# A change to a kernel

A Trainium2 kernel in raw Bass. Each change is traced through the code before it is run; then its result is given, and at the end why.

## The inputs

The reference program's inputs, by name, type and shape:

~~~text
L0_attn_x: float32 [2, 2048, 256]
L0_attn_Wq: float32 [256, 256]
L0_attn_bq: float32 [256]
L0_attn_Wk: float32 [256, 256]
L0_attn_bk: float32 [256]
L0_attn_Wv: float32 [256, 256]
L0_attn_bv: float32 [256]
L0_attn_Wo: float32 [256, 256]
L0_attn_bo: float32 [256]
L0_ffn_w1: float32 [8, 256, 128]
L0_ffn_b1: float32 [8, 128]
L0_ffn_w2: float32 [8, 128, 256]
L0_ffn_b2: float32 [8, 256]
L0_ffn_centroids: float32 [8, 256]
L0_ffn_w_route: float32 [8, 256]
L0_c: float32 [2, 256]
L0_wmod: float32 [256, 1536]
~~~

## The kernel

This version passes the check below. Parts that the changes do not touch are left out, as marked.

~~~python
import math
import concourse.bass as bass
from concourse import mybir
from contextlib import ExitStack
F32 = mybir.dt.float32
F32R = mybir.dt.float32r
ALU = mybir.AluOpType
ACT = mybir.ActivationFunctionType
AXX = mybir.AxisListType.X
P = 128
LN_EPS = 1e-5
DEN_EPS = 1e-6
NORM_EPS2 = 1e-24
GATE_MIN = 0.25
class Unit:
    def __init__(self, it, h, n_units, per_batch):
        self.it, self.h, self.n_units, self.per_batch = it, h, n_units, per_batch
    def plus(self, d):
        k = self.h + d
        return Unit(self.it + k // 2 if k // 2 else self.it, k % 2, self.n_units, self.per_batch)
    def __bool__(self):
        return not isinstance(self.it, int) or 0 <= 2 * self.it + self.h < self.n_units
    def nth(self, i):
        return isinstance(self.it, int) and 2 * self.it + self.h == i
    def count(self, n=1, c=0):
        return self.it * (2 * n) + (self.h * n + c)
    def tile(self, t):
        return self.it * 4 + (2 * self.h + t)
    def batch(self):
        return self.it // (self.per_batch // 2)
def wait(eng, sem, value):
    if isinstance(value, int) and value <= 0:
# ... lines 33 to 42 stand in the diff
    S, E = x.shape
    B = cT.shape[1]
    NE, _, HID = w1.shape
    NC = E // P
    NT = S // P
    NU = NT // 2
    UPB = NU // B
# ... lines 50 to 54 left out
    with ctx:
        def sb(name, shape, dt=F32):
            return ctx.enter_context(nc.sbuf_tensor(name, shape, dt))
        def skip(name, n_bytes):
            sb(name, [P, n_bytes // 4])
        def sem(name):
            return ctx.enter_context(nc.semaphore(name))
        def unit(u):
            return Unit(u // 2, u % 2, NU, UPB)
# ... lines 64 to 71 left out
        x_sb = sb("x_sb", [P, NT, E])
        q_sb = sb("q_sb", [P, NT, E])
        ident = sb("ident", [P, P])
        ones_r = sb("ones_r", [P, P], F32R)
        ones_f = ones_r[:, :].bitcast(F32)
# ... lines 77 to 86 left out
        early = sb("early", [P, NC * 6 * E])
        wmod_sb = early[:, :].rearrange("p (c n) -> p c n", c=NC)
        qz = early[:, 0:2 * E].rearrange("p (t e) -> p t e", t=2)
        wv_sb = early[:, 2 * E:4 * E].rearrange("p (c n) -> p c n", c=NC)
        kv_b = early[:, 4 * E:5 * E].rearrange("p (c n) -> p c n", c=NC)
# ... lines 92 to 99 stand in the diff
        mod_row = sb("mod_row", [P, B, 5, E])
        hid_pair = sb("hid_pair", [P, 2, NP * 4 * P], F32R)
# ... lines 102 to 130 stand in the diff
        w2_raw = w_raw[:, NE:2 * NE, :]
# ... lines 132 to 136 left out
        b2_r = sb("b2_r", [P, E], F32R)
# ... lines 138 to 142 left out
        SLOTS = 4
# ... lines 144 to 149 left out
        nat = sb("nat", [P, SLOTS, 2, E])
        nat_e = sb("nat_e", [P, 2, E])
        tr_f = sb("tr_f", [P, 2, NC, 2 * P])
        skip("ahead_of_tr", 192)
        tr_hi = sb("tr_hi", [P, 3, NC, 2 * P], F32R)
        tr_lo = sb("tr_lo", [P, 3, NC, 2 * P], F32R)
# ... lines 156 to 162 stand in the diff
        z = sb("z", [P, 2, NH])
# ... lines 164 to 173 left out
        gT_f = sb("gT_f", [4 * NE, 2, 2 * P])
        gT_r = sb("gT_r", [P, 2, 2 * P], F32R)
        bank = [ctx.enter_context(nc.psum_tensor(f"bank{i}", [P, 512], F32)) for i in range(8)]
# ... lines 177 to 182 stand in the diff
        scratch = bank[1][:, 2 * P + 8 * NE:]
        logit, second_of, g_sel = (
            scratch[:, 2 * i * NE:2 * (i + 1) * NE].rearrange("p (t e) -> p t e", t=2) for i in range(3))
        d_c = sem("d_c"); d_wmod = [sem(f"d_wmod{k}") for k in range(3)]; d_qk = [sem(f"d_qk{c}") for c in range(NC)]
# ... lines 187 to 199 left out
        w_hi_done = sem("w_hi_done"); w_hi_end = sem("w_hi_end"); w_ready = sem("w_ready")
# ... lines 201 to 211 stand in the diff
        e_st = sem("e_st"); e_stats = sem("e_stats"); e_eps = sem("e_eps"); e_pow = sem("e_pow")
# ... lines 213 to 223 left out
        def wait_alone(eng, met, on, value):
            wait(eng, on, value)
            if not isinstance(value, int):
                eng.sem_inc(met, 1)
# ... lines 228 to 233 left out
        def gated(p):
# ... lines 235 to 242 stand in the diff
            return any(u.nth(j) for j in range(2, 5))
        def weight_rows(i, part):
            if isinstance(i, int) and i >= NE:
                return w2_parts[part][:, i - NE:i - NE + 1, :]
            return w1_parts[part][:, bass.ds(i, 1), :]
        def slot_of(u):
            return u.count() % SLOTS
        def rstd_call(u):
# ... lines 251 to 261 stand in the diff
            return bank[1] if u.nth(0) else bank[0]
# ... lines 263 to 269 left out
        def _(sp):
# ... lines 271 to 276 left out
            def load_wmod(k):
                cols_k = slice(k * 2 * E, (k + 1) * 2 * E)
                sp.dma_start(wmod_sb[:, :, cols_k], wmod_chunks[:, :, cols_k]).then_inc(d_wmod[k], 16)
            load_x(0, 0)
            load_wmod(0)
            for c in range(NC):
# ... lines 283 to 288 stand in the diff
            load_x(1, 1)
            sp.dma_start(w1_raw[:, 0, :, :], w1[:, 0:P, :].rearrange("e p j -> p e j")).then_inc(d_w, 16)
# ... lines 291 to 299 stand in the diff
            sp.dma_start(mod_row[:, :, 4, :], mod_dram[:, 4, :].partition_broadcast(P)).then_inc(bo_got, 16)
            sp.wait_ge(modrow_step, 5)
            for g, k in enumerate(MOD_ROWS):
                sp.dma_start(mod_dram[:, k, :], mod_of[32 * g:32 * g + B, :]).then_inc(mod_put, 16)
# ... lines 304 to 309 stand in the diff
                             x_sb[:, bass.ds(u.tile(0), 2), :]).then_inc(y_out[u.h], 16)
            def put_gates(u):
                wait(sp, e_gT, u.count(1, 1))
                sp.dma_start(g_dram[u.h, :, :], gT_f[0:NE, u.h, :]).then_inc(g_put, 16)
# ... lines 314 to 336 left out
        def _(pool):
            gp = nc.gpsimd
# ... lines 339 to 348 left out
            pool.wait_ge(const_step, 4)
# ... lines 350 to 356 stand in the diff
                if not eps_made:
                    gp.tensor_scalar(neg_mean[:, of, :], mv[:, of, :, 0], -1.0, None, ALU.mult)
                    gp.tensor_scalar(var_eps[:, of, :], mv[:, of, :, 1], LN_EPS, None, ALU.add).then_inc(eps, 1)
                wait(pool, eps, made)
                gp.tensor_tensor(rstd[:, of, :], var_eps[:, of, :], halves, ALU.pow).then_inc(power, 1)
                wait(pool, power, made)
                gp.tensor_tensor(neg_mr[:, of, :], neg_mean[:, of, :], rstd[:, of, :], ALU.mult).then_inc(done, 1)
            def rstd_a(u, n=1):
                wait(pool, a_stats, u.count(1, n))
                wait(pool, a_xn, u.count(1, n - SLOTS))
# ... lines 367 to 390 stand in the diff
                gp.tensor_tensor(xt, xt, of_batch(mod_row[:, :, 4, :], u.batch()).to_broadcast([P, 2, E]), ALU.add)\
                  .then_inc(a_bo, 1)
            def step_a(u):
                if u.nth(UPB + 6):
# ... lines 395 to 406 stand in the diff
                    make_prod(unit(0))
# ... lines 408 to 513 left out
            for u in range(1, NU):
                step_a(unit(u))
                if u == UPB - 2:
# ... lines 517 to 536 stand in the diff
            ac.activation(bqk_r[0:1, :], bqk_raw[0:1, :], ACT.Copy).then_inc(bqk_ready, 1)
            def normalise(u):
# ... lines 539 to 546 stand in the diff
                wait(act, a_tp, u.count(1, 1))
                if u.plus(-2):
                    wait(act, a_lo, lo_calls(u.plus(-2)))
                tp = bank[5][:, :].rearrange(chunks, c=NC)
                for c in range(NC):
# ... lines 552 to 561 stand in the diff
            def negative_part(u, t):
                wait(act, a_qk, u.count(2, t + 1))
                ac.activation(e_sb[:, t, :], bank[2 + t][:, :], ACT.Relu, scale=-1.0).then_inc(a_neg, 1)
            def exp_qk(u, t):
                wait(act, a_neg, u.count(2, t + 1))
                ac.activation(e_sb[:, t, :], e_sb[:, t, :], ACT.Exp, scale=-1.0).then_inc(a_exp, 1)
            def keep_ksum_kv():
                act.wait_ge(f_ksum, B)
# ... lines 570 to 583 stand in the diff
            def hi_o(u):
# ... lines 585 to 605 left out
            def square(u):
                wait(act, e_h, u.count(1, 1))
                wait(act, e_rn, u.count(1, -1))
                for t in range(2):
                    ac.activation(xn[:, t, :], nat_e[:, t, :], ACT.Square,
                                  accum_out=h_n2[:, u.h, t:t + 1]).then_inc(e_sq, 1)
# ... lines 612 to 624 stand in the diff
                    hi_e(unit(0))
# ... lines 626 to 629 left out
                if u.nth(UPB + 6):
# ... lines 631 to 636 stand in the diff
                    cast_weights(u.count(1, 1))
# ... lines 638 to 647 left out
            for c, (tp_done, hf, hi) in enumerate(((a_tp_first, a_hf_first, a_hi_first), (a_tp, a_hf, a_hi))):
                act.wait_ge(tp_done, 1)
                ac.activation(tr_f[:, 0, c, :], bank[5 + c][:, 0:2 * P], ACT.Identity,
                              bias=mod_col[:, c, 0:1], scale=mod_col[:, 2 + c, 0:1]).then_inc(hf, 1)
# ... lines 652 to 657 stand in the diff
                    ac.activation(b2_t, b2_raw, ACT.Copy).then_inc(b2_split, 1)
                    act.wait_ge(warm_done, 1)
                else:
                    rows = slice(32 * (part - 1), 32 * (part - 1) + NE)
# ... lines 662 to 678 left out
            def step_e(u):
# ... lines 680 to 683 left out
# ... lines 684 to 690 stand in the diff
# ... lines 691 to 726 left out
        def _(pe):
            te = nc.tensor
            def mm3(out_ap, l_hi, l_lo, r_hi, r_lo, start, stop, shared=False):
                te.matmul(out_ap, l_hi, r_hi, start=start, stop=False, skip_group_check=shared)
                te.matmul(out_ap, l_hi, r_lo, start=False, stop=False, skip_group_check=shared)
                return te.matmul(out_ap, l_lo, r_hi, start=False, stop=stop, skip_group_check=shared)
# ... lines 733 to 739 left out
            def tp_first():
                pe.wait_ge(a_xn, 1)
                for c, done in enumerate((a_tp_first, a_tp)):
                    for t in range(2):
                        last = te.transpose(bank[5 + c][:, t * P:(t + 1) * P], nat[:, 0, t, c * P:(c + 1) * P], ident[:, :])
# ... lines 745 to 756 stand in the diff
                    if u.nth(0) and t == 0:
                        pe.wait_ge(a_hi if c else a_hi_first, 1)
                        pe.wait_ge(qk_ready, c + 1)
                        for w in (wqk_hi, wqk_lo):
                            te.matmul(bank[2][:, :], tr_hi[:, 0, c, 0:P], w[:, c, :], start=(c == 0 and w is wqk_hi), stop=False)
# ... lines 762 to 769 stand in the diff
                te.matmul(bank[2 + t][:, :], ones_r[:, :], bqk_r[:, :], start=False, stop=True).then_inc(a_qk, 1)
# ... lines 771 to 776 stand in the diff
                                         k_sb[:, u.h, t, :], start=(first_of_batch and t == 0 and c == 0),
# ... lines 778 to 790 stand in the diff
                    attend(unit(1))
# ... lines 792 to 797 stand in the diff
# ... lines 798 to 808 left out
                if u.plus(-1):
# ... lines 810 to 817 stand in the diff
                for c in range(NC):
                    last = te.matmul(bank[0][:, k * B:(k + 1) * B], wmod_sb[:, c, k * P:(k + 1) * P],
                                     c_silu[:, c, :], start=(c == 0), stop=(c == NC - 1))
# ... lines 821 to 833 stand in the diff
# ... lines 834 to 837 left out
            def sum_centroids():
                pe.wait_ge(cent_sq_ready, 1)
                pe.wait_ge(modcol_ready, 1)
                for c in range(NC):
                    last = te.matmul(bank[0][:, 0:NE], ones_f, cent_sq[:, c, :], start=(c == 0), stop=(c == NC - 1))
# ... lines 843 to 853 stand in the diff
# ... lines 854 to 863 left out
            def attend(u):
# ... lines 865 to 870 left out
                for t in range(2):
                    tok = slice(t * P, (t + 1) * P)
                    to = bank[0][:, t * E:(t + 1) * E]
# ... lines 874 to 882 left out
            def route(u):
# ... lines 884 to 891 left out
            def first(u, p):
# ... lines 893 to 897 left out
                if u.nth(0) and p == 0:
# ... lines 899 to 905 stand in the diff
                    for c in range(NC):
                        last = mm3(to, w1_hi[:, c, e, :], w1_lo[:, c, e, :], tr_hi[:, h, c, :], tr_lo[:, h, c, :],
                                   c == 0, c == NC - 1)
                last.then_inc(e_f1, 1)
            def second(u, p):
# ... lines 911 to 918 left out
                for t in range(2):
                    tok = slice(t * P, (t + 1) * P)
                    to = sums(u, t)
# ... lines 922 to 999 left out
        def _(dve):
# ... lines 1001 to 1029 left out
            def split_a(u):
                h = u.h
# ... lines 1032 to 1037 stand in the diff
            dve.wait_ge(c_exp_ready, 1)
            ve.tensor_scalar(c_den[:, :, :], c_exp[:, :, :], 1.0, None, ALU.add).then_inc(silu_step, 1)
            ve.bn_stats(stats[:, 0, 1, :], x_sb[:, 1, :]).then_inc(a_st, 1)
# ... lines 1041 to 1055 left out
            stats_a(u0.plus(1))
# ... lines 1057 to 1062 stand in the diff
            dve.wait_ge(d_small, 16 * N_SMALL)
            TT(cent_sq[:, :, :], route_raw[:, :, 0:NE], route_raw[:, :, 0:NE], ALU.mult).then_inc(cent_sq_ready, 1)
# ... lines 1065 to 1083 left out
            def mod_rows_read():
                dve.wait_ge(modrow_done, 1)
                ve.tensor_scalar(gate_sign, gates, 0.0, 2.0, ALU.is_ge, ALU.mult).then_inc(modrow_step, 1)
                for g in (2, 3):
                    rows = slice(32 * g, 32 * g + B)
# ... lines 1089 to 1098 left out
            def bias_o():
                dve.wait_ge(modrow_step, 5)
                TT(ga_bo, bo_raw, mod_of[0:B, :], ALU.mult).then_inc(bo_ready, 1)
            def feature_map(u, t):
                h = u.h
# ... lines 1104 to 1150 stand in the diff
                by_chunk = product[:, :].rearrange(chunks, c=NC)
                TT(by_chunk, by_chunk, mod_row[:, b:b + 1, 0, :].to_broadcast([P, NC, E]), ALU.mult).then_inc(f_m_read, 1)
# ... lines 1153 to 1259 left out
            def step_e(u):
# ... lines 1261 to 1303 left out
                if u and not at_end(u):
# ... lines 1305 to 1314 stand in the diff
            def ahead_of_norm(u):
# ... lines 1316 to 1318 left out
            def step_a(u):
# ... lines 1320 to 1323 left out
                if any(u.nth(j) for j in range(UPB + 5, UPB + 8)):
# ... lines 1325 to 1336 stand in the diff
                    add_attention(unit(1))
# ... lines 1338 to 1348 stand in the diff
                if u.nth(UPB + 4):
# ... lines 1350 to 1356 left out
                    modulate_e(unit(0))
# ... lines 1358 to 1365 stand in the diff
                    mod_rows_clip()
# ... lines 1367 to 1381 left out
def kernel(**inputs):
# ... lines 1383 to 1386 left out
    B, S, E = a["attn_x"].shape
    route = np.concatenate([a["ffn_centroids"].T, a["ffn_w_route"].T], axis=1)
# ... lines 1389 to 1396 stand in the diff
        "b2": np.concatenate([a["ffn_b2"], a["ffn_b2"]]),
        "cT": a["c"].T,
# ... lines 1399 to 1410 left out
~~~

## The check

Each version is built for the chip and then run in the instruction-level simulator with its race detector on. The run must end, and the outputs must be finite and agree with the reference within bounds. A version can fail by a data race, a semaphore race, a deadlock, NaN or inf, wrong values, a read of memory that it has not written, or a refusal by the build. The simulator fills memory that was never written with NaN and refuses most reads of bytes that still belong to an earlier tile. The race detector takes semaphore waits and drains, with what follows from them, as order. Queue order serves between TensorE's matmuls and transposes, except in the row-tile case below; on another engine it does not order a compute instruction's write after an earlier compute instruction's read, whatever the distance. It also counts as data races, when nothing orders them, two engines on one PSUM bank and 32-partition quadrant, reads included; two matmuls from different row tiles of one tiling mode into one bank and quadrant; and two Pool instructions in which different Q7 cores both read or both write the same 16 partitions, the cores being counted from each operand's start partition. A wait on an engine's compute instruction covers its earlier compute instructions. Most reads of SBUF or PSUM bytes last written under another tensor's name are refused, padding included.

## Change 1, to the kernel above

~~~diff
--- before.py
+++ after.py
@@ -33,10 +33,10 @@
         return
     eng.wait_ge(sem, value)
 HALVES = (0, 64)
-WARM = (24, 6)
+WARM = 24
 N_SMALL = 3
 MOD_ROWS = (0, 3, 1, 2)
-IN_HALVES = 8
+PLAIN = 3
 SINGLE_POWERS = 8
 BO_STEPS = (6, 8, 8, 10, 14, 15)
 def adaln_block(nc, x, wqkvT, rows, cols, woT, w1, w2, b2, cT, wmod, out):
@@ -92,8 +92,9 @@
         kv_m = early[:, 5 * E:6 * E].rearrange("p (c n) -> p c n", c=NC)
         n_prod = 2 * NH * (D + 1)
         prod = early[:, 6 * E:6 * E + n_prod].rearrange("p (k d) -> p k d", d=D + 1)
-        xk_sb = early[:, 6 * E + n_prod:6 * E + n_prod + NC * NC * (P + B)].rearrange(
-            "p (c k n) -> p c k n", c=NC, k=NC)
+        xk_sb = early[:, 6 * E + n_prod:6 * E + n_prod + NC * E].rearrange("p (c n) -> p c n", c=NC)
+        last_scaled_row = early[:, 0:2 * E]
+        wv_first = early[:, 4 * E:6 * E].rearrange("p (c n) -> p c n", c=NC)
         Z_AHEAD = 5
         z_ahead = early[:, 11 * E - Z_AHEAD * 2 * NH:11 * E].rearrange("p (u t h) -> p u t h", u=Z_AHEAD, t=2)
         mod_col = sb("mod_col", [P, 4, B])
@@ -102,29 +103,30 @@
         hid_hi, hid_lo = (hid_pair[:, i, :].rearrange("p (s j n) -> p s j n", s=NP, j=2) for i in range(2))
         setup_r = hid_pair[:, :, :].rearrange("p i n -> p (i n)")
         n_qk = NC * 2 * E
-        wqk_hi, wqk_lo = (setup_r[:, i * n_qk:(i + 1) * n_qk].rearrange("p (c n) -> p c n", c=NC) for i in range(2))
-        wqk_raw = q_sb[:, 0:NC * 2, :].rearrange("p (c k) e -> p c (k e)", c=NC)
+        wqk_parts = [setup_r[:, i * n_qk:(i + 1) * n_qk].rearrange("p (c n) -> p c n", c=NC) for i in range(4)]
+        wqk_hi, wqk_lo = wqk_parts[0:2]
+        fold_parts = [wqk_parts[2:4], wqk_parts[0:2]]
+        wqk_raw = q_sb[:, 12:12 + NC * 2, :].rearrange("p (c k) e -> p c (k e)", c=NC)
         m_hi = sb("m_hi", [P, B, NC, E], F32R)
         m_lo = sb("m_lo", [P, B, NC, E], F32R)
         skip("ahead_of_qz", 64)
         qz_hi = sb("qz_hi", [P, NC, E], F32R)
         qz_lo = sb("qz_lo", [P, NC, E], F32R)
         hid_g = sb("hid_g", [P, 2, 2, 2 * P])
-        k_sum = hid_g
+        last_row = hid_g[:, :, :, :].rearrange("p s j n -> p (s j n)")[:, 0:3 * E]
         g_bc = sb("g_bc", [P, NP, 2, 2 * P])
         setup_f = g_bc[:, :, :, :].rearrange("p s j n -> p (s j n)")
         bqk_raw, bo_raw = setup_f[0:33, 0:2 * E], setup_f[0:B, 2 * E:3 * E]
         b2_raw = setup_f[0:NE, 3 * E:4 * E]
         mod_of = setup_f[:, 4 * E:5 * E]
-        bqk_t = setup_r[0:33, 2 * n_qk:2 * n_qk + 2 * E]
-        b2_t = setup_r[0:NE, 2 * n_qk + 2 * E:2 * n_qk + 3 * E]
+        b2_t = setup_f[0:NE, 5 * E:6 * E].bitcast(F32R)
+        bqk_t = setup_f[0:33, 6 * E:8 * E].bitcast(F32R)
         gate_sign, gate_abs, gate_size = (q_sb[0:64, 8 + k, :] for k in range(3))
         skip("ahead_of_bqk", 128)
         bqk_r = sb("bqk_r", [P, 2 * E], F32R)
         cols_sb = sb("cols_sb", [P, NC * 2 * NE + NC + NE])
         route_raw = cols_sb[:, 0:NC * 2 * NE].rearrange("p (c n) -> p c n", c=NC)
-        bv_sb = cols_sb[:, NC * 2 * NE:NC * 2 * NE + NC]
-        b1_sb = cols_sb[:, NC * 2 * NE + NC:]
+        b1_sb = cols_sb[:, NC * 2 * NE:NC * 2 * NE + NE]
         wo_sb = sb("wo_sb", [P, NC, E])
         w_raw = q_sb[:, NT - 2 * NE:NT, :]
         w1_raw = w_raw[:, 0:NE, :].rearrange("p (c g) (k j) -> p c (g k) j", c=NC, k=E // HID)
@@ -156,7 +158,7 @@
         e_sb = sb("e_sb", [P, 2, 2 * E])
         k_sb = sb("k_sb", [P, 2, 2, E])
         y_g = k_sb[:, 1, :, :]
-        bv_all = sb("bv_all", [P, NC, B])
+        last_scale = sb("last_scale", [P, NC * B])
         ksum_row = sb("ksum_row", [P, B, E])
         ga_bo = ksum_row[0:B, 0, :]
         den = sb("den", [P, 2, NH])
@@ -177,6 +179,9 @@
         chunks = "p (c n) -> p c n"
         mod_dram = nc.dram_tensor("mod_dram", (B, 5, E), F32, kind="Internal").ap()
         g_dram = nc.dram_tensor("g_dram", (2, NE, 2 * P), F32, kind="Internal").ap()
+        folded = [q_sb[:, 4:4 + NC * 2, :].rearrange("p (c k) e -> p c (k e)", c=NC), tr_f.rearrange("p h c n -> p h (c n)")]
+        c_sum = nat_e[0:B, :, :].rearrange("p t e -> p (t e)")
+        cv_sum, bv_raw = gT_f[0:B, 0, :], gT_f[0:B, 1, :]
         xn = bank[7][:, :].rearrange("p (t e) -> p t e", t=2)
         lgT = bank[1][0:4 * NE, 0:2 * P]
         lg = bank[1][:, 2 * P:2 * P + 8 * NE].rearrange("p (t k) -> p t k", t=2)
@@ -201,11 +206,16 @@
         a_bo = sem("a_bo")
         bqk_step = sem("bqk_step"); qk_hi_end = sem("qk_hi_end"); bqk_ready = sem("bqk_ready")
         a_st = sem("a_st"); a_eps = sem("a_eps"); a_stats = sem("a_stats"); a_pow = sem("a_pow"); a_rstd = sem("a_rstd")
+        a_one = sem("a_one"); d_last = sem("d_last"); d_bv = sem("d_bv")
+        c_made = sem("c_made"); c_kept = sem("c_kept"); scale_made = sem("scale_made")
+        scale_kept = sem("scale_kept"); row_scaled = sem("row_scaled"); folded_made = sem("folded_made")
+        fold_hi = sem("fold_hi"); fold_lo = sem("fold_lo"); d_fold = [sem(f"d_fold{b}") for b in range(B)]
+        cv_made = sem("cv_made"); cv_kept = sem("cv_kept"); v_row = sem("v_row"); v_folded = sem("v_folded"); d_vfold = sem("d_vfold")
         a_tp_first = sem("a_tp_first"); a_hf_first = sem("a_hf_first"); a_hi_first = sem("a_hi_first")
-        a_xn = sem("a_xn"); a_tp = sem("a_tp"); a_hf = sem("a_hf"); a_hi = sem("a_hi"); a_hi_end = sem("a_hi_end"); a_lo = sem("a_lo")
+        a_xn = sem("a_xn"); a_tp = sem("a_tp"); a_hf = sem("a_hf"); a_hi = sem("a_hi"); a_lo = sem("a_lo")
         a_qk = sem("a_qk"); a_exp = sem("a_exp"); a_neg = sem("a_neg")
-        a_fm = sem("a_fm"); a_kst = sem("a_kst"); a_kv = sem("a_kv"); f_acc = sem("f_acc"); f_shift = sem("f_shift"); f_kvt = sem("f_kvt"); f_bv = sem("f_bv")
-        f_ksum = sem("f_ksum"); f_ksrow = sem("f_ksrow"); f_step = sem("f_step"); f_kvm = sem("f_kvm")
+        a_fm = sem("a_fm"); a_kv = sem("a_kv"); f_acc = sem("f_acc"); f_kvt = sem("f_kvt")
+        f_ksum = sem("f_ksum"); f_ksrow = sem("f_ksrow"); f_kvm = sem("f_kvm")
         f_m = sem("f_m"); f_m_hi = sem("f_m_hi"); f_m_read = sem("f_m_read"); f_ready = sem("f_ready")
         o_prod = sem("o_prod"); o_den = sem("o_den"); o_z = sem("o_z"); o_qz = sem("o_qz"); o_tp = sem("o_tp")
         o_hi = sem("o_hi"); o_lo = sem("o_lo"); o_y = sem("o_y"); o_x1 = sem("o_x1")
@@ -235,8 +245,10 @@
             return bank[2 + p][:, :] if p == NP - 1 else hid_g[:, p % 2, :, :].rearrange("p j n -> p (j n)")
         def sums(u, t):
             return bank[7 * t][:, 0:E] if u.nth(NU - 1) else bank[6][:, t * E:(t + 1) * E]
-        def cast_late(u):
-            return any(u.nth(j) for j in range(UPB + 1, NU))
+        def plain(u):
+            return any(u.nth(j) for j in range(PLAIN))
+        def weights_of(u):
+            return wqk_parts[0:2] if plain(u) else fold_parts[u.batch()]
         def weights_late(u):
             return any(u.nth(j) for j in range(UPB + 1, UPB + 4))
         def weights_ahead(u):
@@ -251,11 +263,13 @@
             return u if u < SINGLE_POWERS else SINGLE_POWERS + (u - SINGLE_POWERS) // 2
         def lo_calls(u, t=1):
             k = u.count()
-            return 2 * k + t + 1 if k < IN_HALVES else IN_HALVES + k + 1
+            return 2 * k + t + 1 if k < PLAIN else PLAIN + k + 1
         def xk_bank(b):
             return bank[6 if b else 4][:, :]
         def kvt(b, c):
-            return bank[6][:, E + c * P:E + (c + 1) * P] if b else bank[1][:, c * (P + B):(c + 1) * (P + B)]
+            return bank[6][:, E + c * P:E + (c + 1) * P] if b else bank[1][:, c * P:(c + 1) * P]
+        def last_feature(n):
+            return ident[:, P - 1:P].to_broadcast([P, n])
         def z_of(u):
             return next((z_ahead[:, j, :, :] for j in range(Z_AHEAD) if u.nth(j)), z[:, :, :])
         def norm_bank(u):
@@ -283,6 +297,7 @@
                 sp.dma_start(wqk_raw[:, c, :], wqkvT[c * P:(c + 1) * P, 0:2 * E]).then_inc(d_qk[c], 16)
                 if c == 0:
                     load_x(0, 1)
+            sp.dma_start(last_row, wqkvT[E - 1, :].partition_broadcast(P)).then_inc(d_last, 16)
             load_wmod(1)
             load_wmod(2)
             load_x(1, 0)
@@ -291,9 +306,15 @@
             sp.dma_start(w1_raw[:, 1, :, :], w1[:, P:2 * P, :].rearrange("e p j -> p e j")).then_inc(d_w, 16)
             sp.dma_start(w2_raw, w2.rearrange("e p d -> p e d")).then_inc(d_w, 16)
             sp.dma_start(wo_sb[:, :, :], woT.rearrange("(c p) n -> p c n", p=P)).then_inc(d_wo, 16)
+            def put_rows(b):
+                sp.wait_ge(c_kept, 1)
+                sp.wait_ge(folded_made, NC * (b + 1))
+                sp.dma_start(folded[b][P - 1:P, 1, :], c_sum[b:b + 1, :]).then_inc(d_fold[b], 16)
             for it in range(2, NU // 2):
                 load_x(it, 0)
                 load_x(it, 1)
+                if it == 2:
+                    put_rows(0)
             sp.wait_ge(bo_ready, 1)
             sp.dma_start(mod_dram[:, 4, :], ga_bo).then_inc(bo_put, 16)
             sp.wait_ge(bo_put, 16)
@@ -304,6 +325,11 @@
             sp.wait_ge(mod_put, 16 * len(MOD_ROWS))
             sp.dma_start(mod_row[:, :, 0:4, :], mod_dram[:, 0:4, :].partition_broadcast(P)).then_inc(mod_got, 16)
             sp.dma_start(wv_sb, wqkvT[:, 2 * E:3 * E].rearrange("(c p) n -> p c n", p=P)).then_inc(d_wv, 16)
+            put_rows(1)
+            sp.wait_ge(cv_kept, 1)
+            sp.wait_ge(v_folded, B)
+            for b, to in enumerate((wv_first, wv_sb)):
+                sp.dma_start(to[P - 1:P, 1, :], cv_sum[b:b + 1, :]).then_inc(d_vfold, 16)
             def store(u):
                 wait(sp, e_y, u.count(1, 1))
                 sp.dma_start(out_tiles[:, bass.ds(u.tile(0), 2), :],
@@ -350,7 +376,10 @@
             gp.affine_select(out=heads, in_=heads, compare_op=ALU.is_ge, fill=0.0,
                              base=D - 1, pattern=[[D, P // D], [0, D]], channel_multiplier=-1)\
               .then_inc(const_ready, 1)
-            gp.memset(k_sum[:, :, :, :], 0.0).then_inc(a_kst, 1)
+            gp.memset(nat[:, PLAIN, :, E - 1:E], 1.0).then_inc(a_one, 1)
+            def one_for_last(u):
+                wait(pool, a_tp, u.count(1, 1))
+                gp.memset(nat[:, slot_of(u), :, E - 1:E], 1.0).then_inc(a_one, 1)
             def make_rstd(made, i, n, eps, power, done, eps_made=False):
                 of = slice(i, i + n)
                 halves = minus_half[:, 0:2 * n].rearrange("p (i t) -> p i t", t=2)
@@ -367,24 +396,23 @@
                 make_rstd(rstd_call(u.count()) + 1, slot_of(u), n, a_eps, a_pow, a_rstd)
             def split_lo(u):
                 h = u.h
-                if cast_late(u):
-                    wait(pool, a_hi_end, u.count(1, 1) - (UPB + 1))
-                else:
-                    wait(pool, a_hi, u.count(1, 1))
+                wait(pool, a_hi, u.count(1, 1))
                 wait(pool, a_qk, u.count(2, -2))
-                for t in range(2) if u.count() < IN_HALVES else (None,):
-                    tok = slice(None) if t is None else slice(t * P, (t + 1) * P)
+                for t in range(2):
+                    tok = slice(t * P, (t + 1) * P)
                     gp.tensor_tensor(tr_lo[:, h, :, tok], tr_f[:, h, :, tok], tr_hi[:, h, :, tok].bitcast(F32),
                                      ALU.subtract).then_inc(a_lo, 1)
+            def low_folded(b, c):
+                pool.wait_ge(fold_hi, NC * b + c + 1)
+                gp.tensor_tensor(fold_parts[b][1][:, c, :], folded[b][:, c, :], fold_parts[b][0][:, c, :].bitcast(F32),
+                                 ALU.subtract).then_inc(fold_lo, 1)
             def split_weights_lo(i):
-                pool.wait_ge(w_hi_end, i + 1)
+                if i < 3 or UPB + 1 <= i <= UPB + 3:
+                    pool.wait_ge(w_hi_end, i + 1 if i < 3 else 3 + i - UPB)
+                else:
+                    pool.wait_ge(w_hi_done, i + 1 - 3 - 3 * (i > UPB + 3))
                 gp.tensor_tensor(weight_rows(i, 1), w_raw[:, i:i + 1, :], weight_rows(i, 0).bitcast(F32), ALU.subtract)\
                   .then_inc(w_ready, 1)
-            def add_ksum(u):
-                b = u.batch()
-                wait(pool, a_fm, u.count(2, 2))
-                wait_alone(pool, met_g, a_kst, u.count(1, 1))
-                gp.tensor_tensor(k_sum[:, b, :, :], k_sum[:, b, :, :], k_sb[:, u.h, :, :], ALU.add).then_inc(a_kst, 1)
             def add_bo(u):
                 wait_alone(pool, met_g, a_xn, u.count(1, 1))
                 xt = x_sb[:, bass.ds(u.tile(0), 2), :]
@@ -395,12 +423,20 @@
                     rstd_e(unit(0))
                 if any(u.nth(j) for j in range(SINGLE_POWERS - 2)):
                     rstd_a(u.plus(2))
-                if u.plus(1):
+                if plain(u):
+                    one_for_last(u)
+                if plain(u.plus(1)):
                     split_lo(u.plus(1))
-                if u.plus(-1):
-                    add_ksum(u.plus(-1))
+                if u.nth(1):
+                    for c in range(NC):
+                        low_folded(0, c)
+                if u.nth(5):
+                    for c in range(NC):
+                        low_folded(1, c)
                 if weights_ahead(u):
                     split_weights_lo(u.count(1, -2))
+                if u.plus(-3):
+                    split_weights_lo(u.count())
                 if u.nth(UPB + 2):
                     pool.wait_ge(f_ksrow, 1)
                     gp.memset(prod[:, :, D:D + 1], DEN_EPS)
@@ -517,20 +553,20 @@
                     normalise_centroids()
             norm_e(u0)
             make_qz(unit(2))
-            add_ksum(unit(NU - 1))
             pipeline(gp, step_e, -1, 6, NU - 6)
         @block.scalar
         def _(act):
             ac = nc.scalar
             act.dma_start(c_sb[:, :, :], cT.rearrange("(c p) b -> p c b", p=P)).then_inc(d_c, 16)
-            act.dma_start(bqk_raw[0:1, :], rows[:, 0:2 * E]).then_inc(d_bias, 16)
+            act.dma_start(bqk_raw[0:B, :], rows[0, 0:2 * E].partition_broadcast(B)).then_inc(d_bias, 16)
             act.dma_start(bqk_raw[32:33, :], rows[:, 0:2 * E]).then_inc(d_bias, 16)
             act.wait_ge(d_c, 16)
             ac.activation(c_exp[:, :, :], c_sb[:, :, :], ACT.Exp, scale=-1.0).then_inc(c_exp_ready, 1)
-            small = [(bo_raw, rows[0, 2 * E:3 * E].partition_broadcast(B)), (cols_sb[:, :], cols), (b2_raw, b2[0:NE, :])]
+            small = [(bo_raw, rows[0, 2 * E:3 * E].partition_broadcast(B)), (cols_sb[:, 0:NC * 2 * NE + NE], cols), (b2_raw, b2[0:NE, :])]
             assert len(small) == N_SMALL
             for to, of in small:
                 act.dma_start(to, of).then_inc(d_small, 16)
+            act.dma_start(bv_raw, rows[0, 3 * E:4 * E].partition_broadcast(B)).then_inc(d_bv, 16)
             act.wait_ge(zero_rows, 1)
             act.wait_ge(d_bias, 32)
             ac.activation(bqk_t[32:33, :], bqk_raw[32:33, :], ACT.Copy).then_inc(bqk_step, 1)
@@ -539,8 +575,9 @@
                 i = slot_of(u)
                 wait(act, a_rstd, rstd_call(u.count()) + 1)
                 wait(act, a_kv, u.count(1, 1 - SLOTS))
+                n = E if plain(u) else E - 1
                 for t in range(2):
-                    last = ac.activation(nat[:, i, t, :], x_sb[:, u.tile(t), :], ACT.Identity,
+                    last = ac.activation(nat[:, i, t, 0:n], x_sb[:, u.tile(t), 0:n], ACT.Identity,
                                          bias=neg_mr[:, i, t:t + 1], scale=rstd[:, i, t:t + 1])
                 last.then_inc(a_xn, 1)
             def modulate(u, b):
@@ -552,10 +589,28 @@
                     last = ac.activation(tr_f[:, u.h, c, :], tp[:, c, :], ACT.Identity,
                                          bias=of_batch(mod_col[:, c, :], b), scale=of_batch(mod_col[:, 2 + c, :], b))
                 last.then_inc(a_hf, 1)
-            def cast_activations(u):
-                wait(act, a_hf, u.count(1, 1))
+            def cast_transposed(u):
+                wait(act, a_tp, u.count(1, 1))
                 wait(act, a_qk, u.count(2, -2))
-                ac.activation(tr_hi[:, u.h, :, :], tr_f[:, u.h, :, :], ACT.Copy).then_inc(a_hi_end, 1)
+                ac.activation(tr_hi[:, u.h, :, :].rearrange("p c n -> p (c n)"), bank[5][:, :], ACT.Copy).then_inc(a_hi, 1)
+            def scale_last_row(b):
+                act.wait_ge(d_last, 16)
+                act.wait_ge(scale_kept, 1)
+                wait(act, folded_made, NC * b)
+                ac.activation(last_scaled_row, last_row[:, 0:2 * E], ACT.Identity,
+                              scale=last_scale[:, b:b + 1]).then_inc(row_scaled, 1)
+            def scale_last_value_row():
+                act.wait_ge(folded_made, NC * B)
+                for b in range(B):
+                    last = ac.activation(last_scaled_row[:, b * E:(b + 1) * E], last_row[:, 2 * E:3 * E], ACT.Identity,
+                                         scale=last_scale[:, b:b + 1])
+                last.then_inc(v_row, 1)
+            def cast_folded(b, c):
+                act.wait_ge(folded_made, NC * b + c + 1)
+                if c == NC - 1:
+                    act.wait_ge(d_fold[b], 16)
+                wait(act, a_qk, 2 * PLAIN * b)
+                ac.activation(fold_parts[b][0][:, c, :], folded[b][:, c, :], ACT.Copy).then_inc(fold_hi, 1)
             def cast_weights(i):
                 act.wait_ge(d_w, 48)
                 ac.activation(weight_rows(i, 0), w_raw[:, i:i + 1, :], ACT.Copy).then_inc(w_hi_end, 1)
@@ -570,14 +625,11 @@
                 act.wait_ge(f_kvt, NC * B)
                 ac.activation(ksum_row[:, 1, :], bank[6][:, 0:E], ACT.Copy)
                 ac.activation(kv_b[:, :, :].rearrange("p c n -> p (c n)"), bank[6][:, E:2 * E], ACT.Copy).then_inc(f_ksrow, 1)
-            def scale_xk(b):
+            def keep_xk(b):
                 act.wait_ge(a_kv, UPB * (b + 1))
-                wait(act, f_kvm, b)
-                for c in range(NC):
-                    last = ac.activation(xk_sb[:, c, :, 0:P],
-                                         xk_bank(b)[:, c * E:(c + 1) * E].rearrange("p (k n) -> p k n", k=NC), ACT.Identity,
-                                         scale=mod_col[:, 2 + c, b:b + 1])
-                last.then_inc(f_acc, 1)
+                wait(act, f_ksum, b)
+                wait(act, f_kvt, NC * b)
+                ac.activation(xk_sb[:, :, :].rearrange("p c n -> p (c n)"), xk_bank(b), ACT.Copy).then_inc(f_acc, 1)
             def hi_m(b, product):
                 act.wait_ge(f_m_read, b + 1)
                 ac.activation(m_hi[:, b, :, :].rearrange("p c n -> p (c n)"), product[:, :], ACT.Copy).then_inc(f_m_hi, 1)
@@ -612,13 +664,13 @@
             def step_a(u):
                 if u.nth(UPB + 4):
                     hi_m(0, bank[1])
+                if u.nth(UPB + 1):
+                    keep_xk(0)
                 negative_part(u, 0)
-                if u.nth(UPB + 1):
-                    scale_xk(0)
-                if u.plus(1):
+                if plain(u.plus(1)):
                     modulate(u.plus(1), u.plus(1).batch())
-                if u.plus(1) and cast_late(u.plus(1)):
-                    cast_activations(u.plus(1))
+                elif u.plus(1):
+                    cast_transposed(u.plus(1))
                 exp_qk(u, 0)
                 if u.nth(NU - 1):
                     square(unit(0))
@@ -631,6 +683,16 @@
                     hi_o(unit(1))
                 if u.plus(2):
                     normalise(u.plus(2))
+                if u.nth(1):
+                    for c in range(NC):
+                        cast_folded(0, c)
+                if u.nth(3):
+                    scale_last_row(1)
+                if u.nth(5):
+                    for c in range(NC):
+                        cast_folded(1, c)
+                if u.nth(6):
+                    scale_last_value_row()
                 if u.nth(UPB + 4):
                     hi_o(unit(0))
                 if u.plus(1) and weights_late(u.plus(1)):
@@ -652,6 +714,7 @@
                 act.wait_ge(hf, 1)
                 ac.activation(tr_hi[:, 0, c, :], tr_f[:, 0, c, :], ACT.Copy).then_inc(hi, 1)
             normalise(u0.plus(1))
+            scale_last_row(0)
             def split_b2_hi(part):
                 if part == 0:
                     act.wait_ge(d_small, 16 * N_SMALL)
@@ -684,7 +747,7 @@
                 if u.nth(0):
                     keep_ksum_kv()
                 if u.nth(-1):
-                    scale_xk(1)
+                    keep_xk(1)
                 if u.plus(3):
                     hi_o(u.plus(3))
                 if u:
@@ -745,12 +808,20 @@
                     last.then_inc(done, 1)
             def tp_a(u):
                 wait(pe, a_xn, u.count(1, 1))
-                wait(pe, a_hf, u.count(1, 0))
+                if plain(u.plus(-1)):
+                    wait(pe, a_hf, u.count(1, 0))
+                else:
+                    wait(pe, a_lo, lo_calls(u.plus(-1)))
+                if u.nth(PLAIN):
+                    pe.wait_ge(a_one, 1)
                 transposes(nat[:, slot_of(u), :, :], bank[5]).then_inc(a_tp, 1)
             def qk(u, t):
                 h = u.h
                 if not u.nth(0) or t:
                     wait(pe, a_lo, lo_calls(u, t))
+                if t == 0 and (u.nth(PLAIN) or u.nth(UPB)):
+                    pe.wait_ge(fold_lo, NC * (u.batch() + 1))
+                w_hi, w_lo = weights_of(u)
                 tok = slice(t * P, (t + 1) * P)
                 wait(pe, a_fm, u.count(2, t - 1))
                 for c in range(NC):
@@ -762,8 +833,12 @@
                         pe.wait_ge(a_lo, c + 1)
                         te.matmul(bank[2][:, :], tr_lo[:, 0, c, 0:P], wqk_hi[:, c, :], start=False, stop=False)
                         continue
-                    mm3(bank[2 + t][:, :], tr_hi[:, h, c, tok], tr_lo[:, h, c, tok],
-                        wqk_hi[:, c, :], wqk_lo[:, c, :], c == 0, False)
+                    last = mm3(bank[2 + t][:, :], tr_hi[:, h, c, tok], tr_lo[:, h, c, tok],
+                        w_hi[:, c, :], w_lo[:, c, :], c == 0, not plain(u) and c == NC - 1)
+                    if not plain(u) and c == NC - 1:
+                        last.then_inc(a_qk, 1)
+                if not plain(u):
+                    return
                 if u.nth(0) and t == 0:
                     pe.wait_ge(ones_ready, 1)
                     pe.wait_ge(bqk_ready, 2)
@@ -771,6 +846,8 @@
             def xk(u):
                 b, first_of_batch, last_of_batch = u.batch(), u.nth(0) or u.nth(UPB), u.nth(UPB - 1) or u.nth(NU - 1)
                 wait(pe, a_fm, u.count(2, 2))
+                if plain(u):
+                    wait(pe, a_one, u.count(1, 2))
                 for t in range(2):
                     for c in range(NC):
                         last = te.matmul(xk_bank(b)[:, c * E:(c + 1) * E], nat[:, slot_of(u), t, c * P:(c + 1) * P],
@@ -778,13 +855,19 @@
                                          stop=(last_of_batch and t == 1), skip_group_check=True)
                 last.then_inc(a_kv, 1)
             def kv_of(b, c):
-                pe.wait_ge(d_wv, 16)
+                pe.wait_ge(d_vfold, 16 * B)
                 pe.wait_ge(f_acc, b + 1)
-                pe.wait_ge(f_shift, 1)
+                values = wv_sb if b else wv_first
                 for k in range(NC):
-                    last = te.matmul(kvt(b, c), wv_sb[:, k, c * P:(c + 1) * P], xk_sb[:, k, c, 0:P if b else P + B],
+                    last = te.matmul(kvt(b, c), values[:, k, c * P:(c + 1) * P], xk_sb[:, k, c * P:(c + 1) * P],
                                      start=(k == 0), stop=(k == NC - 1))
                 last.then_inc(f_kvt, 1)
+            def value_constants():
+                pe.wait_ge(d_wv, 16)
+                pe.wait_ge(c_kept, 1)
+                for c in range(NC):
+                    last = te.matmul(bank[1][0:B, 0:E], mod_col[:, c, :], wv_sb[:, c, :], start=(c == 0), stop=(c == NC - 1))
+                last.then_inc(cv_made, 1)
             def step_a(u):
                 qk(u, 0)
                 if u.nth(NU - 1):
@@ -792,6 +875,8 @@
                     tp_e(unit(0))
                 if u.plus(1):
                     tp_a(u.plus(1))
+                if u.nth(6):
+                    value_constants()
                 if u.nth(UPB + 1):
                     sum_k(0, bank[0][:, 0:E])
                 if u.nth(UPB + 2):
@@ -810,8 +895,9 @@
                     xk(u.plus(-1))
             u0 = unit(0)
             pe.wait_ge(zero_first, 1)
-            for _ in range(WARM[0]):
-                te.matmul(bank[3][:, 0:E], b2_r[:, 0:P], b2_r[:, :], start=True, stop=True)
+            for _ in range(WARM):
+                last = te.matmul(bank[3][:, 0:E], b2_r[:, 0:P], b2_r[:, :], start=True, stop=True)
+            last.then_inc(warm_done, 1)
             pe.wait_ge(d_wmod[0], 16)
             pe.wait_ge(silu_ready, 1)
             for k in range(4):
@@ -821,13 +907,17 @@
             last.then_inc(modcol_done, 1)
             pe.wait_ge(const_ready, 1)
             tp_first()
-            for _ in range(WARM[1]):
-                last = te.matmul(bank[3][:, 0:E], b2_r[:, 0:P], b2_r[:, :], start=True, stop=True)
-            last.then_inc(warm_done, 1)
+            pe.wait_ge(modcol_ready, 1)
+            te.matmul(bank[7][:, 0:B], last_feature(P), mod_col[:, 3, :], start=True, stop=True).then_inc(scale_made, 1)
+            for c in range(NC):
+                pe.wait_ge(d_qk[c], 16)
+                last = te.matmul(bank[1][0:B, :], mod_col[:, c, :], wqk_raw[:, c, :], start=(c == 0), stop=(c == NC - 1))
+            last.then_inc(c_made, 1)
             def mod_rows():
                 pe.wait_ge(d_wmod[1], 16)
                 pe.wait_ge(d_wmod[2], 16)
                 pe.wait_ge(wide_ready, 1)
+                pe.wait_ge(scale_kept, 1)
                 for c in range(NC):
                     for g, k in enumerate(MOD_ROWS):
                         last = te.matmul(bank[7][32 * g:32 * (g + 1), 0:E], c_wide[:, c, :],
@@ -843,11 +933,9 @@
                 last.then_inc(cent_done, 1)
             step_a(unit(1))
             def sum_k(b, to):
-                pe.wait_ge(a_kst, UPB * (b + 1) + 1)
+                pe.wait_ge(f_acc, b + 1)
                 pe.wait_ge(cent_n2_ready, 1)
-                for t in range(2):
-                    last = te.matmul(to, ones_f, k_sum[:, b, t, :], start=(t == 0), stop=(t == 1))
-                last.then_inc(f_ksum, 1)
+                te.matmul(to, last_feature(P), xk_sb[:, 1, :], start=True, stop=True).then_inc(f_ksum, 1)
             def make_m(b, to):
                 pe.wait_ge(d_wo, 16)
                 pe.wait_ge(f_kvm, b + 1)
@@ -899,7 +987,7 @@
                     pe.wait_ge(w_ready, NU)
                     pe.wait_ge(a_fm, 2 * NU - 1)
                 if u.nth(0) and p == NP - 1:
-                    pe.wait_ge(a_hf, NU)
+                    pe.wait_ge(a_lo, PLAIN + NU)
                 for j in range(2):
                     e = 2 * p + j
                     to = bank[2 + p][:, 2 * P * j:2 * P * (j + 1)]
@@ -1032,6 +1120,30 @@
                 wait(dve, a_hf, u.count(1, 1))
                 wait(dve, a_qk, u.count(2, -2))
                 ve.tensor_copy(tr_hi[:, h, :, :], tr_f[:, h, :, :]).then_inc(a_hi, 1)
+            def low_transposed(u):
+                wait(dve, a_hi, u.count(1, 1))
+                wait(dve, a_qk, u.count(2, -2))
+                TT(tr_lo[:, u.h, :, :].rearrange("p c n -> p (c n)"), bank[5][:, :],
+                   tr_hi[:, u.h, :, :].rearrange("p c n -> p (c n)").bitcast(F32), ALU.subtract).then_inc(a_lo, 1)
+            def fold(b, c):
+                dve.wait_ge(row_scaled, b + 1)
+                if b:
+                    dve.wait_ge(a_lo, 2 * PLAIN)
+                ve.scalar_tensor_tensor(folded[b][:, c, :], wqk_raw[:, c, :], mod_col[:, 2 + c, b:b + 1], last_scaled_row,
+                                        ALU.mult, ALU.subtract).then_inc(folded_made, 1)
+            def keep_c():
+                dve.wait_ge(c_made, 1)
+                TT(c_sum, bank[1][0:B, :], bqk_raw[0:B, :], ALU.add).then_inc(c_kept, 1)
+            def keep_value_constants():
+                dve.wait_ge(cv_made, 1)
+                dve.wait_ge(d_bv, 16)
+                TT(cv_sum, bank[1][0:B, 0:E], bv_raw, ALU.add).then_inc(cv_kept, 1)
+            def fold_values(b):
+                dve.wait_ge(v_row, 1)
+                for c in range(NC):
+                    last = ve.scalar_tensor_tensor((wv_sb if b else wv_first)[:, c, :], wv_sb[:, c, :], mod_col[:, 2 + c, b:b + 1],
+                                                   last_scaled_row[:, b * E:(b + 1) * E], ALU.mult, ALU.subtract)
+                last.then_inc(v_folded, 1)
             u0 = unit(0)
             dve.wait_ge(x_in[0], 16)
             ve.bn_stats(stats[:, 0, 0, :], x_sb[:, 0, :])
@@ -1057,6 +1169,8 @@
             eps_a(u0.plus(1))
             dve.wait_ge(qk_hi_end, 1)
             low_weights(1)
+            dve.wait_ge(scale_made, 1)
+            ve.tensor_copy(last_scale[:, 0:B], bank[7][:, 0:B]).then_inc(scale_kept, 1)
             for c, hi in enumerate((a_hi_first, a_hi)):
                 dve.wait_ge(hi, 1)
                 TT(tr_lo[:, 0, c, :], tr_f[:, 0, c, :], tr_hi[:, 0, c, :].bitcast(F32), ALU.subtract).then_inc(a_lo, 1)
@@ -1104,47 +1218,30 @@
                 wait(dve, a_exp, u.count(2, t + 1))
                 if t == 0:
                     wait(dve, a_kv, u.count(1, -1))
-                    wait(dve, a_kst, u.count(1, 0))
+                    if u.nth(2):
+                        dve.wait_ge(fold_lo, NC)
+                    if u.nth(6):
+                        dve.wait_ge(folded_made, NC * B)
                 ve.scalar_tensor_tensor(q_sb[:, u.tile(t), :], bank[2 + t][:, 0:E], 1.0, e_sb[:, t, 0:E],
                                         ALU.add, ALU.max)
                 ve.scalar_tensor_tensor(k_sb[:, h, t, :], bank[2 + t][:, E:2 * E], 1.0, e_sb[:, t, E:2 * E],
                                         ALU.add, ALU.max).then_inc(a_fm, 1)
-            def keep_shifts():
-                dve.wait_ge(modcol_ready, 1)
-                for c in range(NC):
-                    last = ve.tensor_copy(xk_sb[:, c, :, P:], mod_col[:, c:c + 1, :].to_broadcast([P, NC, B]))
-                last.then_inc(f_shift, 1)
             def split_weights(u):
                 i = u.count()
                 dve.wait_ge(d_w, 48)
-                src = w_raw[:, i:i + 1, :]
-                hi = weight_rows(i, 0)
-                if weights_late(u):
-                    wait(dve, w_hi_end, 3 + u.count(1, 1) - (UPB + 1))
-                else:
-                    ve.tensor_copy(hi, src).then_inc(w_hi_done, 1)
-                    wait(dve, w_hi_done, i + 1 - 3 - 3 * (i > UPB + 3))
-                TT(weight_rows(i, 1), src, hi.bitcast(F32), ALU.subtract).then_inc(w_ready, 1)
+                if not weights_late(u):
+                    ve.tensor_copy(weight_rows(i, 0), w_raw[:, i:i + 1, :]).then_inc(w_hi_done, 1)
             def keep_ksum(b, sums):
                 dve.wait_ge(f_ksum, b + 1)
                 ve.tensor_copy(ksum_row[:, b, :], sums).then_inc(f_ksrow, 1)
-            def mask_kv(b, c):
-                dve.wait_ge(f_ksrow, b + 1)
-                dve.wait_ge(f_kvt, NC * b + c + 1)
-                made = kv_b[:, c, :] if b else kvt(b, c)[:, 0:P]
-                ve.scalar_tensor_tensor(kv_b[:, c, :], ksum_row[:, b, c * P:(c + 1) * P], bv_all[:, c, b:b + 1],
-                                        made, ALU.mult, ALU.add).then_inc(f_step, 1)
-            def shift_bias():
-                dve.wait_ge(f_kvt, NC)
-                for c in range(NC):
-                    last = TT(bv_all[:, c, :], kvt(0, c)[:, P:], bv_sb[:, c:c + 1].to_broadcast([P, B]), ALU.add)
-                last.then_inc(f_bv, 1)
-                dve.wait_ge(f_bv, 1)
             def place_kv(b):
-                dve.wait_ge(f_step, NC * (b + 1))
-                wait(dve, f_m, b)
+                dve.wait_ge(f_kvt, NC * (b + 1))
+                if b:
+                    dve.wait_ge(f_ksrow, B)
+                    dve.wait_ge(f_m, b)
                 mask = head_mask[:, :].rearrange("p (o n) -> p o n", o=1).to_broadcast([P, NC, P])
-                TT(kv_m, kv_b, mask, ALU.mult).then_inc(f_kvm, 1)
+                made = kv_b if b else bank[1][:, 0:E].rearrange(chunks, c=NC)
+                TT(kv_m, made, mask, ALU.mult).then_inc(f_kvm, 1)
             def scale_m(b, product):
                 dve.wait_ge(f_m, b + 1)
                 dve.wait_ge(mod_got, 16)
@@ -1305,10 +1402,7 @@
                     lo_hid(u, NP - 1)
                 if u.plus(5) and not u.nth(-1):
                     denominators(u.plus(5))
-                if u.nth(2):
-                    mask_kv(1, 0)
                 if u.nth(3):
-                    mask_kv(1, 1)
                     place_kv(1)
                 if u.nth(4):
                     scale_m(1, bank[7])
@@ -1325,12 +1419,12 @@
                     denominators(u.plus(-3 - UPB))
                 if u.plus(-3):
                     split_weights(u)
-                if u.nth(UPB):
-                    dve.wait_ge(w_ready, UPB + 1)
-                if u.nth(NU - 1):
-                    dve.wait_ge(w_ready, NU)
-                if u.plus(1) and not cast_late(u.plus(1)):
+                if plain(u.plus(1)):
                     split_a(u.plus(1))
+                elif u.plus(1):
+                    low_transposed(u.plus(1))
+                if u.count() >= UPB:
+                    dve.wait_ge(w_ready, 2 * (u.count() - UPB) + 2)
                 feature_map(u, 0)
                 if u.nth(NU - 1):
                     lo_e(unit(0))
@@ -1338,11 +1432,7 @@
                 feature_map(u, 1)
                 if u.nth(UPB + 1):
                     keep_ksum(0, bank[0][:, 0:E])
-                    keep_shifts()
                 if u.nth(UPB + 2):
-                    shift_bias()
-                    mask_kv(0, 0)
-                    mask_kv(0, 1)
                     place_kv(0)
                 if u.nth(UPB + 3):
                     scale_m(0, bank[1])
@@ -1358,8 +1448,20 @@
                 for k in ahead_of_norm(u.count()):
                     stats_a(unit(k))
             stats_a(unit(2))
+            keep_c()
             for u in range(NU):
                 step_a(unit(u))
+                if u == 0:
+                    for c in range(NC):
+                        fold(0, c)
+                if u == 4:
+                    for c in range(NC):
+                        fold(1, c)
+                if u == 6:
+                    keep_value_constants()
+                if u == 7:
+                    for b in range(B):
+                        fold_values(b)
                 if u == 1:
                     mod_rows_read()
                 if u == 2:
@@ -1389,8 +1491,8 @@
     given = {
         "x": a["attn_x"].reshape(B * S, E),
         "wqkvT": np.concatenate([a["attn_Wq"].T, a["attn_Wk"].T, a["attn_Wv"].T], axis=1),
-        "rows": np.concatenate([a["attn_bq"], a["attn_bk"], a["attn_bo"]]).reshape(1, 3 * E),
-        "cols": np.concatenate([route[:P], route[P:], a["attn_bv"].reshape(2, P).T, a["ffn_b1"].T], axis=1),
+        "rows": np.concatenate([a["attn_bq"], a["attn_bk"], a["attn_bo"], a["attn_bv"]]).reshape(1, 4 * E),
+        "cols": np.concatenate([route[:P], route[P:], a["ffn_b1"].T], axis=1),
         "woT": a["attn_Wo"].T,
         "w1": a["ffn_w1"],
         "w2": a["ffn_w2"],
~~~

### Trace

1. The hunks in order.
- Constants: `WARM` becomes 24, `IN_HALVES` goes, `PLAIN = 3`.
- Views: `xk_sb` shrinks; `last_scaled_row` is `early[:, 0:2E]`, `wv_first` is `early[:, 4E:6E]`. `wqk_parts` makes four parts of `hid_pair`; `wqk_raw` moves to `q_sb` tiles 12..15. `last_row` takes `hid_g`; `b2_t` and `bqk_t` move to `g_bc`; `folded` is `q_sb` tiles 4..7 and `tr_f`; `c_sum` is `nat_e`; `cv_sum` and `bv_raw` are in `gT_f`.
- Semaphores: `a_one`, `fold_hi`, `fold_lo`, `folded_made`, `c_kept` and others are new; `a_hi_end`, `a_kst`, `f_step`, `f_shift`, `f_bv` go.
- SP: `last_row` load, `put_rows`, value rows.
- Pool: ones into `nat`, `split_lo` only for plain units, `low_folded`, all low weights; `add_ksum` goes.
- Act: `cast_transposed`, `scale_last_row`, `cast_folded`, `keep_xk`.
- PE: folded weights in `qk`, `value_constants`, constants in banks 7 and 1, a one-matmul `sum_k`.
- DVE: `low_transposed`, `fold`, `keep_c`, `fold_values`, a shorter `split_weights` and a changed `place_kv`.
- Host: `rows` and `cols` are repacked.

2. Sizes. `range(UPB + 5, UPB + 8)` together with `NU - 1` fits UPB = 8, NU = 16, NT = 32; E = 256, NC = 2. With NE = 8, `w_raw` is `q_sb` tiles 16..31. Then `setup_r` has 2·NP·4·P = 4096 columns, and four parts of `n_qk` = 1024 fill it exactly. `setup_f` has 2048 = 8E columns, so `bqk_t` at 6E:8E just fits.

3. Do query writes overrun the weights parked in `q_sb`? Unit u writes tiles 2u and 2u+1. Tiles 4..7 belong to units 2 and 3, and `feature_map(2, 0)` has `dve.wait_ge(fold_lo, NC)`, behind the last reads of `folded[0]`. Tiles 12..15 belong to units 6 and 7, and unit 6 waits `folded_made` 4. Tiles 16 onward start at unit 8, with `2 * (u.count() - UPB) + 2`: 2 at u = 8 and 16 at u = 15. Covered.

4. Weight counts. Low weight 3 waits `w_hi_done` 1, weight 8 waits 6, weight 12 waits 12+1−3−3 = 7; DVE casts 3..8 and then 12..15, which agrees. Weight 9 waits `w_hi_end` 3+9−8 = 4, after the three early casts. Only Pool now increments `w_ready`.

5. Could `last_scaled_row` overwrite adaLN weights still needed? Chunk 0, columns 0:2E are read by the matmuls that end in `modcol_done`. On PE the `scale_made` matmul comes later, and Act waits `scale_kept`, which follows it. `mod_rows` waits for chunks 1 and 2, and bank 7 is protected there by its new `scale_kept` wait.

6. The row DMA. `fold` writes all partitions of `folded[b]`, then `put_rows` waits `folded_made` NC·(b+1) and `c_kept` before replacing partition 127 of chunk 1. `cast_folded` of chunk 1 waits `d_fold[b]`. At u = 0 `fold(0, c)` needs `row_scaled` 1, which Act issues ahead of its step loop. No cycle shows in this chain.

7. Is feature 255 equal to one? Slot 3 gets it from the first memset; slots 0..2 from `one_for_last`, after the transposes of their plain unit. `normalise` later writes only E−1 columns. `xk(0)`, `xk(1)`, `xk(2)` wait `a_one` 2, 3, 4, one per memset. `tp_a(3)` waits 1. That holds.

8. Next, `a_lo`, which has two producers. Unit 0: DVE, two increments (1, 2). Units 1 and 2: Pool's `split_lo`, two each (3..6). From unit 3: DVE's `low_transposed`, one each (7 onward). `lo_calls(2, 0)` = 5, `lo_calls(2, 1)` = 6, `lo_calls(3)` = 7. The question is whether DVE's increment for unit 3 is held behind Pool's second half of unit 2.

9. What releases `low_transposed(3)`: `wait(dve, a_hi, 4)` and `a_qk` ≥ 4. In `a_hi`, unit 0 gives 1, `split_a(1)` 2, `split_a(2)` 3, and Act's `cast_transposed(3)` gives 4. Act runs that in step 2 after `negative_part(2, 0)`, so `qk(2, 0)` has finished and `a_lo` reached 5. The first half of unit 2 is therefore ordered. `cast_transposed(3)` also needs `a_tp` 4.

10. PE's step 2 issues `qk(2, 0)`, then `tp_a(3)`. Because unit 2 is plain, `tp_a(3)` takes the `a_hf` branch (3), with `a_xn` 4 and `a_one` 1. None of these covers the second half of `split_lo(2)`: `a_xn` 4 traces to `rstd_a(3)`, which Pool issues in step 1 ahead of `split_lo(2)`, and `a_hf` 3 precedes the split altogether. The `a_lo` branch of `tp_a` starts at unit 4.

11. Does DVE reach it by another route? In step 2 `low_transposed(3)` precedes `feature_map(2, 0)`. The `fold_lo` wait there would cover Pool's split, but it comes afterwards. `qk(3, 0)` waits `fold_lo` too, again later than `qk(2, 1)`. Act's `cast_folded(0, c)` waits only on DVE and the DMA. Some neighbouring lines are left out, but every printed wait of this chain stops short of the second half.

12. Consequence by numbers. With `a_lo` at 5, Pool still owes `tr_lo[:, 0, :, 128:256]`. PE transposes unit 3, Act casts it, DVE increments `a_lo` to 6. The printed step issues `tp_a(3)` straight after the first half, so the `qk(2, 1)` wait for 6 does not hold that chain back. It can be met by DVE's increment, and PE would then read low parts that Pool is still writing. Usual timing has Pool finish first, but no wait makes it so. The same semaphore value has two unordered sources.

13. Remaining places. `tp_a(4)` waits 7, the sum of all seven increments, so it closes. `fold(1, c)` waits 6 on DVE, which by then has passed `fold_lo` NC. `kv_m` overlaying `wv_first` chunk 1 is written after `f_kvt` NC. `last_feature` is a zero-step stationary operand, whose partitions still come from dim 0, as the Trainium skill's SBUF page requires. The DVE `low_transposed` has one PSUM and one SBUF input, within the PSUM page's limit of one PSUM tensor.

14. Weighing. Counts, overlays and the folded arithmetic look consistent. The one open place is `a_lo` at 6, where Pool's second half for unit 2 and DVE's unit 3 can each satisfy PE's wait. Wrong values or a data race would only follow on an unusual schedule; the unordered increment is there on every schedule. The forecast is a semaphore race.

Verdict before the run: it fails with a semaphore race (chance of passing: 22 in 100).

### Result

The version failed with a semaphore race.

~~~text
SemaphoreRace: DVE (I-4406) increments semaphore 182:a_lo from 6 to 7 and is not ordered after PE (I-2142)'s wait for it >= 6, which can be met by Pool (I-317) (incremented it to 6) and also by this update: on hardware the wait may pass after either.
~~~

## Trying a fix

Steps 8 to 12 found it: PE (I-2142) is `qk(2, 1)` waiting for `a_lo` 6, Pool (I-317) is `split_lo(2)`'s second half, DVE (I-4406) is `low_transposed(3)`. The DVE must wait for all 2·`PLAIN` increments before adding its first single one.

~~~diff
--- before.py
+++ after.py
@@ -1122,4 +1122,6 @@
                 ve.tensor_copy(tr_hi[:, h, :, :], tr_f[:, h, :, :]).then_inc(a_hi, 1)
             def low_transposed(u):
+                if u.nth(PLAIN):
+                    dve.wait_ge(a_lo, 2 * PLAIN)
                 wait(dve, a_hi, u.count(1, 1))
                 wait(dve, a_qk, u.count(2, -2))
~~~

The count of 6 is now reached only through both halves of unit 2, and every DVE increment from unit 3 follows them, so PE's wait at 6 is unambiguous. Pool issues that split in its step 1 and needs nothing from DVE's step 2, so no cycle shows. The handover of `a_hi` from DVE to Act is already ordered through `qk(2, 0)`. The main risk is another fault of this large change that the first message hid, perhaps in left-out lines. Chance of passing: 66 in 100.

The patched version passed the check.

The pass confirms that DVE's unit 3 increment was the unordered one; it does not test the wait on a chip. The wait cures the fault and gives up only the overlap of DVE's unit 3 subtraction with Pool's second half of unit 2; `feature_map(2, 0)`, next on DVE, already waited for `fold_lo`, which Pool adds after that half. "The DVE must wait" is too strong: `tp_a(3)` waiting for `a_lo` 6 would order it too. That the PE wait is `qk(2, 1)` is likely; its call is left out.

## Why change 1 failed

The rule comes from the check and the message: an increment that a wait did not count but that can also meet it must be ordered after that wait, or after the increments that the wait counted.

Before the change one handover was ordered: DVE added to `a_lo` only for unit 0, and Pool's `split_lo(1)` waited for `a_hi` 2, which DVE adds in `split_a(1)`, after them. From there on only Pool added to it. The change hands the semaphore back to DVE without such a wait.

A chip can be harmed: the Trainium skill's architecture page says that engines synchronize only through semaphores, so PE could read `tr_lo` while Pool still writes it (not run).

The trace in hindsight. Steps 9 to 12 decided it, and they hold. The message confirms the pair of engines and the value 6; its run had Pool first, so 6 to 7 on DVE, where step 12 followed the other order, 5 to 6.

Step 2 took its sizes by inference. Step 12 rests on where `qk(2, 1)` is issued, which is left out, and step 11 on printed waits only; the message settles that the order was missing. The patched version settles that the other overlays and counts hold in the simulator, not on a chip.

To carry over. When a change lets a second engine increment a counting semaphore, check for each waited value that every increment which the wait does not count is ordered after that wait or after the increments that it counts; otherwise add that order or give each producer its own semaphore.
